# A change to a kernel

A Trainium2 kernel in raw Bass. Each change is traced through the code before it is run; then its result is given, and at the end why.

## The inputs

The reference program's inputs, by name, type and shape:

~~~text
x: float32 [64, 64, 128]
ctx_1024: float32 [64, 64, 128]
itok_BxS2_0_2047: int32 [64, 64]
mask_BxSxS2_bf1: bool [64, 64, 64]
g_xattn: float32 [4]
g_ffn: float32 [4]
L0_xattn_Wq: float32 [128, 128]
L0_xattn_bq: float32 [128]
L0_xattn_Wk: float32 [128, 128]
L0_xattn_bk: float32 [128]
L0_xattn_Wv: float32 [128, 128]
L0_xattn_bv: float32 [128]
L0_xattn_Wo: float32 [128, 128]
L0_xattn_bo: float32 [128]
L0_ffn_w_gate: int32 [384, 128]
L0_ffn_w_up: int32 [384, 128]
L0_ffn_w_down: int32 [128, 384]
L1_xattn_Wk: float32 [128, 128]
L1_xattn_bk: float32 [128]
L1_xattn_Wq: float32 [128, 128]
L1_xattn_bq: float32 [128]
L1_xattn_Wv: float32 [128, 128]
L1_xattn_bv: float32 [128]
L1_xattn_Wo: float32 [128, 128]
L1_xattn_bo: float32 [128]
L1_ffn_router_w: float32 [128, 8]
L1_ffn_router_b: float32 [8]
L1_ffn_w1: float32 [8, 128, 256]
L1_ffn_w2: float32 [8, 128, 256]
L1_ffn_w3: float32 [8, 256, 128]
L2_xattn_W_q: float32 [128, 128]
L2_xattn_b_q: float32 [128]
L2_xattn_W_k: float32 [128, 128]
L2_xattn_b_k: float32 [128]
L2_xattn_W_v: float32 [128, 128]
L2_xattn_b_v: float32 [128]
L2_xattn_W_o: float32 [128, 128]
L2_xattn_b_o: float32 [128]
L2_ffn_w_fc: float32 [512, 128]
L2_ffn_b_fc: float32 [512]
L2_ffn_w_proj: float32 [128, 512]
L2_ffn_b_proj: float32 [128]
L3_xattn_Wq: float32 [128, 128]
L3_xattn_bq: float32 [128]
L3_xattn_Wk: float32 [128, 128]
L3_xattn_bk: float32 [128]
L3_xattn_Wv: float32 [128, 128]
L3_xattn_bv: float32 [128]
L3_xattn_Wo: float32 [128, 128]
L3_xattn_bo: float32 [128]
L3_ffn_gate_w: float32 [512, 128]
L3_ffn_up_w: float32 [512, 128]
L3_ffn_down_w: float32 [128, 512]
L3_ffn_s_in: float32 [1]
L3_ffn_s_in_down: float32 [1]
~~~

## The kernel

This version passes the check below. Parts that the changes do not touch are left out, as marked.

~~~python
from contextlib import ExitStack
import concourse.bass as bass
from concourse import mybir
F32 = mybir.dt.float32
BF16 = mybir.dt.bfloat16
I32 = mybir.dt.int32
U32 = mybir.dt.uint32
U8 = mybir.dt.uint8
ALU = mybir.AluOpType
ACT = mybir.ActivationFunctionType
AX = mybir.AxisListType
P = 128
B, S, D = 64, 64, 128
T = B * S // P
NS = 2
IT = T // NS
H, HD = 16, 8
RG, HL = 4, 4
VW = HD + 1
SCALE = HD ** -0.5
MASKED = 2.0 ** 100
F0, F0C = 384, 3
E, CAP, EH = 8, 1024, 256
HALF = CAP // 2
SLOTS = E * CAP
F2 = 512
Q32, Q16 = 32, 16
STAGES = 8
LN_AFTER = {0: 0, 1: 1, 2: 2, 4: 3, 5: 4, 6: 5}
C_ID, C_TRI, C_ONE, C_DUP, C_CAUSAL = 0, 128, 256, 384, 512
C_PAR, C_PAIR, C_REV, C_EPS, C_HALF = 576, 578, 580, 588, 590
C_END = 591
def flamingo(nc, x_d, ctx_d, mask_d, gx_d, gf_d, attn_d, f0_d, moe_d, f2_d, f3_d, const_d, out_d):
    def attention_order(eng, half):
        half(0, 0, 0, None, None, None)
        half(1, 0, 1, 0, None, None)
        half(0, 1, 1, 0, 0, None)
        with eng.Fori(0, IT - 2) as j:
            half(1, j + 1, j + 2, j + 1, j, j)
            half(0, j + 2, j + 2, j + 1, j + 1, j)
        half(1, IT - 1, None, IT - 1, IT - 2, IT - 2)
        half(0, None, None, IT - 1, IT - 1, IT - 2)
        half(1, None, None, None, IT - 1, IT - 1)
        half(0, None, None, None, None, IT - 1)
    def ffn_order(eng, half):
        half(1, 0, None, None)
        half(0, 0, 0, None)
        with eng.Fori(0, IT - 1) as j:
            half(1, j + 1, j, j)
            half(0, j + 1, j + 1, j)
        half(1, None, IT - 1, IT - 1)
        half(0, None, None, IT - 1)
    with ExitStack() as stack:
        def sb(name, shape, dt=F32):
            return stack.enter_context(nc.sbuf_tensor(name, shape, dt))
        def sem(name):
            return stack.enter_context(nc.semaphore(name))
        def sems(name):
            return [sem(f"{name}{s}") for s in range(NS)]
        slots_d = [nc.dram_tensor(f"slots{k}", [SLOTS, D], F32, kind="Internal").ap() for k in range(2)]
        eo_d = nc.dram_tensor("expert_out", [SLOTS, D], F32, kind="Internal").ap()
# ... lines 62 to 64 left out
        parity = cst[:, C_PAR:C_PAR + 2]
        pair = cst[:, C_PAIR:C_PAIR + 2]
# ... lines 67 to 69 left out
        ident_b = sb("ident_b", [P, P], BF16)
# ... lines 71 to 86 left out
        bq, bk, bv = ([sb(f"b{n}{l}", [D, 1]) for l in range(4)] for n in "qkv")
        bo = [sb(f"bo{l}", [1, D]) for l in range(4)]
        bkp = [sb(f"bkp{l}", [D, 2]) for l in range(4)]
# ... lines 90 to 100 left out
        wT = sb("wT", [P, 5, F2], BF16)
# ... lines 102 to 116 left out
        kT = [sb(f"kT{s}", [D, 2, P]) for s in range(NS)]
        vbd = [sb(f"vbd{s}", [P, 2 * H * VW]) for s in range(NS)]
        qbd = [sb(f"qbd{s}", [D, P, 2]) for s in range(NS)]
        rowmax = [sb(f"rowmax{s}", [P, H]) for s in range(NS)]
        sm = [sb(f"sm{s}", [P, 2 * 512]) for s in range(NS)]
        pr = [sb(f"pr{s}", [P, 2, 512]) for s in range(NS)]
# ... lines 123 to 152 left out
        ga = [[sm[s][:, k * HALF:(k + 1) * HALF] for k in range(2)] for s in range(NS)]
        us, gg, gT = pr, hid, qa
        ps = stack.enter_context(nc.psum_tensor("ps", [P, 8, 512], F32))
        def bank(s, n):
            return ps[:, 4 * s + n, :]
        def bank_b(s, n):
            return ps[:, 4 * s + n, :].bitcast(BF16)
        const_in, x_in, ctx_in = sem("const_in"), sem("x_in"), sem("ctx_in")
        attn_in, small_in, w0_in, blk_in, mask_in = (sem(n) for n in ("attn_in", "small_in", "w0_in", "blk_in", "mask_in"))
        dve_prep, pe_prep, act_prep, pool_prep = (sem(n) for n in ("dve_prep", "pe_prep", "act_prep", "pool_prep"))
        ctxT_psum, ctxT_ready = sem("ctxT_psum"), sem("ctxT_ready")
        wt_psum, wt_ready = sem("wt_psum"), sem("wt_ready")
        wq_ready, wamax_ready, prep_step, y_bias_ready = sem("wq_ready"), sem("wamax_ready"), sem("prep_step"), sem("y_bias_ready")
        zero_set, zero_done = sem("zero_set"), sem("zero_done")
        rstd_first, rstd_moe = sem("rstd_first"), sem("rstd_moe")
        stats0, mv0 = sem("stats0"), sem("mv0")
        xn_ready, xnT_psum, xnT_ready, y_ready, x_done = (sems(n) for n in ("xn_ready", "xnT_psum", "xnT_ready", "y_ready", "x_done"))
        stats_ready, aggr_ready, mv_ready, rstd_ready = (sems(n) for n in ("stats_ready", "aggr_ready", "mv_ready", "rstd_ready"))
        x_biased = sems("x_biased")
        ctxt_ready, kv_psum, kv_ready, q_psum, qbd_ready = (sems(n) for n in ("ctxt_ready", "kv_psum", "kv_ready", "q_psum", "qbd_ready"))
        s_psum, rowmax_ready, sm_ready, smT_psum, p_ready = (sems(n) for n in ("s_psum", "rowmax_ready", "sm_ready", "smT_psum", "p_ready"))
        o_psum, rden_ready, o_ready, oT_psum, oT_ready = (sems(n) for n in ("o_psum", "rden_ready", "o_ready", "oT_psum", "oT_ready"))
        gu_psum, gate_ready, h0_ready = (sems(n) for n in ("gu_psum", "gate_ready", "h0_ready"))
        quant_x, quant_h, xq_ready, h_psum, hid_ready, hq_ready, hqT_psum, hqT_ready = (sems(n) for n in (
            "quant_x", "quant_h", "xq_ready", "h_psum", "hid_ready", "hq_ready", "hqT_psum", "hqT_ready"))
        xn_kept = sem("xn_kept")
        route_step, oh_ready, e_ready, count_psum, rows_ready = (sem(n) for n in (
            "route_step", "oh_ready", "e_ready", "count_psum", "rows_ready"))
        sent = sem("sent")
        ew_in = [sem(f"ew_in{p}") for p in range(2)]
        slots_in, g_ready, gT_psum, gT_ready, uv_psum, us_ready, hm_ready, hT_ready, eo_psum, eo_ready, eo_stored = (
            sems(n) for n in ("slots_in", "g_ready", "gT_psum", "gT_ready", "uv_psum", "us_ready", "hm_ready", "hT_ready",
                              "eo_psum", "eo_ready", "eo_stored"))
        GG = 4
# ... lines 187 to 191 left out
        def _(sp):
# ... lines 193 to 197 left out
            for l in range(4):
                for dst, src in zip((wq, wk, wv, wo), attn_d[l][0:4]):
                    sp.dma_start(dst[l][:, :], src).then_inc(attn_in, 16)
                for dst, src in zip((bq, bk, bv), attn_d[l][4:7]):
                    sp.dma_start(dst[l][:, :], src.rearrange("(p a) -> p a", a=1)).then_inc(attn_in, 16)
                sp.dma_start(bo[l][:, :], attn_d[l][7].rearrange("(a n) -> a n", a=1)).then_inc(attn_in, 16)
            for n in range(2):
# ... lines 205 to 217 left out
            def load_weights(p, e):
                for n in range(2):
                    sp.dma_start(ew[p][:, n, :], moe_d[2 + n].rearrange("e d h -> d e h")[:, bass.ds(e, 1), :].rearrange("d e h -> d (e h)")
                                 ).then_inc(ew_in[p], 16)
                sp.dma_start(ew[p][:, 2, :].rearrange("p (c d) -> p c d", d=D),
                             moe_d[4].rearrange("e (c p) d -> p (e c) d", p=P)[:, bass.ds(2 * e, 2), :]).then_inc(ew_in[p], 16)
            def load_slots(s, e):
                for k in range(2):
                    sp.dma_start(ga[s][k].rearrange("p (c d) -> p c d", d=D),
                                 slots_d[k].rearrange("(n p) d -> p n d", p=P)[:, bass.ds(8 * e + 4 * s, 4), :]).then_inc(slots_in[s], 16)
            def store_eo(s, e):
                sp.wait_ge(eo_ready[s], e + 2)
                sp.dma_start(eo_d.rearrange("(n p) d -> p n d", p=P)[:, bass.ds(8 * e + 4 * s, 4), :],
                             eo_sb[:, bass.ds((2 * e + s) * HALF, HALF)].rearrange("p (c d) -> p c d", d=D)).then_inc(eo_stored[s], 16)
# ... lines 232 to 236 left out
            def expert(e, p, more_slots, more_weights):
                if more_slots:
                    for s in range(NS):
                        sp.wait_ge(gT_psum[s], e + 1)
                        load_slots(s, e + 1)
                if more_weights:
                    for s in range(NS):
                        sp.wait_ge(eo_psum[s], e + 1)
                    load_weights(p, e + 2)
                for s in range(NS):
                    store_eo(s, e)
# ... lines 248 to 260 left out
        def _(pe):
# ... lines 262 to 270 left out
            for l in range(4):
                last = nc.tensor.matmul(ps[0:1, 2, l * D:(l + 1) * D], bv[l][:, :], wo[l][:, :], start=True, stop=True)
            last.then_inc(pe_prep, 1)
            pe.wait_ge(dve_prep, 1)
            for n in range(3):
                for c in range(F0C):
                    last = nc.tensor.transpose(ps[:, 3 + n, c * P:(c + 1) * P], w_rawf[:, n, c, :], ident)
            last.then_inc(pe_prep, 1)
            pe.wait_ge(y_bias_ready, 4)
            for l in range(4):
                last = nc.tensor.matmul(ps[:, 2, l * D:(l + 1) * D], one_row, y_bias[l][:, :], start=True, stop=True)
            last.then_inc(pe_prep, 1)
            for n in range(5):
                pe.wait_ge(wq_ready, n + 1)
                if n >= 2:
                    pe.wait_ge(wt_ready, n - 1)
                for c in range(4):
                    last = nc.tensor.transpose(bank_b(1, 2 + n % 2)[:, c * P:(c + 1) * P], w_q[:, n, c * P:(c + 1) * P], ident_b[:, :])
                last.then_inc(wt_psum, 1)
            pe.wait_ge(wt_ready, 5)
            pe.wait_ge(ctxT_ready, T // 4)
            pe.wait_ge(dve_prep, 3)
            def turn_xn(k, i, s):
                pe.wait_ge(xn_ready[s], IT * k + i + 1)
                nc.tensor.transpose(bank(s, 0)[:, 0:P], xn[s][:, :], ident).then_inc(xnT_psum[s], 1)
            def turn_xq(k, i, s):
                pe.wait_ge(xq_ready[s], IT * (k // 7) + i + 1)
                nc.tensor.transpose(bank_b(s, 0)[:, 0:P], xq[s][:, :], ident_b[:, :]).then_inc(xnT_psum[s], 1)
            def attention(l):
                k = 2 * l
                def half(x, new, ahead, other, old, oldest):
                    y = 1 - x
                    if new is not None:
                        turn_xn(k, new, x)
                        pe.wait_ge(ctxt_ready[x], IT * l + new + 1)
                        nc.tensor.matmul(bank(x, 1)[:, 0:P], wk[l][:, :], ctxt[x][:, :, 0, :], start=True, stop=True)
                        for b in range(2):
                            twice = ctxt[x][:, b, :, :].rearrange("d r q -> d (r q)")
                            last = nc.tensor.matmul(bank(x, 1)[:, (1 + b) * P:(2 + b) * P], twice, wv[l][:, :], start=True, stop=True)
                        last.then_inc(kv_psum[x], 1)
                        pe.wait_ge(xnT_ready[x], IT * k + new + 1)
                        nc.tensor.matmul(bank(x, 0)[:, P:2 * P], wq[l][:, :], xnT[x][:, :], start=True, stop=True).then_inc(q_psum[x], 1)
                    if other is not None:
                        pe.wait_ge(sm_ready[y], IT * l + other + 1)
                        for b in range(2):
                            for r in range(RG):
                                c = (2 * r + b) * P
                                last = nc.tensor.transpose(bank(y, b)[:, r * P:(r + 1) * P], sm[y][:, c:c + P], ident)
                        last.then_inc(smT_psum[y], 1)
                    if old is not None:
                        pe.wait_ge(o_ready[x], IT * l + old + 1)
                        nc.tensor.transpose(bank(y, 3)[:, 0:P], o_sb[x][:, :], ident).then_inc(oT_psum[x], 1)
                    if new is not None:
                        pe.wait_ge(qbd_ready[x], IT * l + new + 1)
                        pe.wait_ge(kv_ready[x], IT * l + new + 1)
                        if oldest is not None:
                            pe.wait_ge(x_done[y], IT * k + oldest + 1)
                        for b in range(2):
                            for r in range(RG):
                                if b == 0 and l == 1:
                                    lowered = amask[:, bass.ds((new * NS + x) * 2 * S, 2 * S)].rearrange("q (b k) -> q b k", b=2).unsqueeze(2).broadcast_to([S, 2, 2, S])
                                    nc.tensor.matmul(bank(x, r)[:, 0:4 * S], dup_b[:, :], lowered, start=True, stop=False, skip_group_check=True)
                                rows = slice(32 * r, 32 * r + 32)
                                last = nc.tensor.matmul(bank(x, r)[:, 2 * b * S:(2 * b + 2) * S],
                                                        qbd[x][rows, b * S:(b + 1) * S, :].rearrange("d q h -> d (q h)"),
                                                        kT[x][rows, :, b * S:(b + 1) * S], start=(l != 1), stop=True, skip_group_check=True,
                                                        tile_position=(32 * r, 0))
                        last.then_inc(s_psum[x], 1)
                    if old is not None:
                        pe.wait_ge(oT_ready[x], IT * l + old + 1)
                        nc.tensor.matmul(bank(y, 3)[:, P:2 * P], oT[x][:, :], wo[l][:, :], start=True, stop=True).then_inc(y_ready[x], 1)
                    if other is not None:
                        pe.wait_ge(p_ready[y], IT * l + other + 1)
                        for b in range(2):
                            for r in range(RG):
                                heads = vbd[y][:, b * H * VW + r * 4 * VW:b * H * VW + (r + 1) * 4 * VW].rearrange("p (a h w) -> p a h w", a=2, h=2)
                                dst = bank(y, 2)[b * S:(b + 1) * S, r * 4 * VW:(r + 1) * 4 * VW].rearrange("p (a h w) -> p a h w", a=2, h=2)
                                probs = pr[y][:, b, r * P:(r + 1) * P].rearrange("p (q h) -> p h q", h=2)
                                for h2 in range(2):
                                    last = nc.tensor.matmul(dst[:, :, h2, :], probs[:, h2, :], heads[:, :, h2, :], start=True, stop=True,
                                                            skip_group_check=True)
                        last.then_inc(o_psum[y], 1)
                attention_order(pe, half)
            attention(0)
            def ffn0(x, ahead, now, last_one):
                y = 1 - x
                if ahead is not None:
                    turn_xn(1, ahead, y)
                if now is not None:
                    pe.wait_ge(xnT_ready[x], IT * 1 + now + 1)
                    for n in range(2):
                        for c in range(F0C):
                            last = nc.tensor.matmul(bank(x, 1 + n)[:, c * P:(c + 1) * P], w0T[:, n, c, :], xnT[x][:, :], start=True, stop=True)
                    last.then_inc(gu_psum[x], 1)
                if last_one is not None:
                    pe.wait_ge(h0_ready[y], last_one + 1)
                    for c in range(F0C):
                        last = nc.tensor.matmul(bank(y, 3)[:, P:2 * P], hid[y][:, c * P:(c + 1) * P], w0T[:, 2, c, :], start=(c == 0), stop=(c == F0C - 1))
                    last.then_inc(y_ready[y], 1)
            ffn_order(pe, ffn0)
            attention(1)
            def router(x, ahead, now, last_one):
                if ahead is not None:
                    turn_xn(3, ahead, 1 - x)
                if now is not None:
                    pe.wait_ge(xnT_ready[x], IT * 3 + now + 1)
                    nc.tensor.matmul(bank(x, 3)[:, 0:E], xnT[x][:, :], rw[:, :], start=True, stop=False)
                    nc.tensor.matmul(bank(x, 3)[:, 0:E], one_row, rb[:, :], start=False, stop=True).then_inc(y_ready[x], 1)
            ffn_order(pe, router)
            pe.wait_ge(oh_ready, 2)
            for k in range(2):
                nc.tensor.matmul(ps[:, 0, k * T * E:(k + 1) * T * E], tri, oh[:, k, :], start=True, stop=True)
                last = nc.tensor.matmul(ps[:, 1, k * T * E:(k + 1) * T * E], ones, oh[:, k, :], start=True, stop=True)
            last.then_inc(count_psum, 1)
            pe.wait_ge(rows_ready, 1)
            with pe.Fori(0, E // 2) as j:
                for p in range(2):
                    e = 2 * j + p
                    for s in range(NS):
                        pe.wait_ge(g_ready[s], e + 1)
                        for c in range(4):
                            last = nc.tensor.transpose(bank(s, 0)[:, c * P:(c + 1) * P], gg[s][:, c * P:(c + 1) * P], ident)
                        last.then_inc(gT_psum[s], 1)
                    pe.wait_ge(ew_in[p], 48 * (j + 1))
                    for s in range(NS):
                        pe.wait_ge(gT_ready[s], e + 1)
                        pe.wait_ge(eo_ready[s], e + 1)
                        for c in range(2):
                            nc.tensor.matmul(bank(s, (1, 3)[c]), ew[p][:, 1, c * P:(c + 1) * P], gT[s][:, :], start=True, stop=True)
                            nc.tensor.matmul(bank(s, (2, 0)[c]), ew[p][:, 0, c * P:(c + 1) * P], gT[s][:, :], start=True, stop=True
                                             ).then_inc(uv_psum[s], 1)
                    for s in range(NS):
# ... lines 403 to 411 left out
            def blockwise(k, wide, down):
                f = k // 7
                def half(x, ahead, now, last_one):
                    y = 1 - x
                    if last_one is not None:
                        pe.wait_ge(hq_ready[y], IT * f + last_one + 1)
                        for c in range(4):
                            last = nc.tensor.transpose(bank_b(y, 0)[:, P + c * P:P + (c + 1) * P], hq[y][:, c * P:(c + 1) * P], ident_b[:, :])
                        last.then_inc(hqT_psum[y], 1)
                    if now is not None:
                        pe.wait_ge(xnT_ready[x], IT * k + now + 1)
                        for n, w in enumerate(wide):
                            last = nc.tensor.matmul(bank(x, 1 + n), xqT[x][:, :], wT[:, w, :], start=True, stop=(f == 1))
                        if f == 0:
                            last = nc.tensor.matmul(bank(x, 1), ones_b[0:3, :], bias3[:, 0:F2], start=False, stop=True)
                        last.then_inc(h_psum[x], 1)
                    if last_one is not None:
                        pe.wait_ge(hqT_ready[y], IT * f + last_one + 1)
                        for c in range(4):
                            last = nc.tensor.matmul(bank(y, 3)[:, P:2 * P], hqT[y][:, c * P:(c + 1) * P], wT[:, down, c * P:(c + 1) * P],
                                                    start=(c == 0), stop=(c == 3 and f == 1))
                        if f == 0:
                            last = nc.tensor.matmul(bank(y, 3)[:, P:2 * P], ones_b[0:3, :], bias3[:, F2:F2 + D], start=False, stop=True)
                        last.then_inc(y_ready[y], 1)
                    if ahead is not None:
                        turn_xq(k, ahead, y)
# ... lines 438 to 442 left out
        def _(act):
            act.dma_start(g_sb[:, 0:4], gx_d.rearrange("(a n) -> a n", a=1).broadcast_to([P, 4])).then_inc(small_in, 16)
            act.dma_start(g_sb[:, 4:8], gf_d.rearrange("(a n) -> a n", a=1).broadcast_to([P, 4])).then_inc(small_in, 16)
            act.dma_start(rw[:, :], moe_d[0]).then_inc(small_in, 16)
            act.dma_start(rb[:, :], moe_d[1].rearrange("(a n) -> a n", a=1)).then_inc(small_in, 16)
            act.dma_start(brow[:, 0:F2], f2_d[1].rearrange("(a n) -> a n", a=1).broadcast_to([3, F2])).then_inc(small_in, 16)
            act.dma_start(brow[:, F2:F2 + D], f2_d[3].rearrange("(a n) -> a n", a=1).broadcast_to([3, D])).then_inc(small_in, 16)
            for n in range(2):
                act.dma_start(s_io[:, n:n + 1], f3_d[3 + n].rearrange("(a n) -> a n", a=1).broadcast_to([P, 1])).then_inc(small_in, 16)
            act.wait_ge(small_in, 16 * 8)
            nc.scalar.activation(tg[:, :], g_sb[:, :], ACT.Tanh).then_inc(act_prep, 1)
            for g in range(T // 4):
                act.wait_ge(ctxT_psum, g + 1)
                nc.scalar.activation(ctxT[:, 4 * g * P:4 * (g + 1) * P], ps[:, g % 2, :], ACT.Copy).then_inc(ctxT_ready, 1)
            for n in range(5):
                act.wait_ge(wt_psum, n + 1)
                nc.scalar.activation(wT[:, n, :], bank_b(1, 2 + n % 2)[:, 0:F2], ACT.Copy).then_inc(wt_ready, 1)
            def empty_xnT(k, i, s):
                act.wait_ge(xnT_psum[s], IT * k + i + 1)
                nc.scalar.activation(xnT[s][:, :], bank(s, 0)[:, 0:P], ACT.Copy).then_inc(xnT_ready[s], 1)
            def attention(l):
                k = 2 * l
                def half(x, new, ahead, other, old, oldest):
                    y = 1 - x
                    if new is not None:
                        empty_xnT(k, new, x)
                        act.wait_ge(kv_psum[x], IT * l + new + 1)
                        for a in range(2):
                            nc.scalar.activation(kT[x][:, a, :], bank(x, 1)[:, 0:P], ACT.Identity, scale=pair[:, a:a + 1], bias=bkp[l][:, a:a + 1])
                        for a in range(2):
                            part = slice(a * S, (a + 1) * S)
                            dst = vbd[x][part, :].rearrange("p (r a h w) -> p a r h w", a=2, h=2, w=VW)[:, a, :, :, 0:HD]
                            src = bank(x, 1)[part, P:3 * P].rearrange("p (r a h w) -> p a r h w", a=2, h=2, w=HD)[:, a, :, :, :]
                            last = nc.scalar.activation(dst, src, ACT.Copy)
                        last.then_inc(kv_ready[x], 1)
                    if old is not None:
                        act.wait_ge(oT_psum[x], IT * l + old + 1)
                        nc.scalar.activation(oT[x][:, :], bank(y, 3)[:, 0:P], ACT.Copy).then_inc(oT_ready[x], 1)
                    if other is not None:
                        act.wait_ge(smT_psum[y], IT * l + other + 1)
                        nc.scalar.activation(pr[y][:, :, :], ps[:, 4 * y:4 * y + 2, :], ACT.Exp, scale=SCALE).then_inc(p_ready[y], 1)
                attention_order(act, half)
            def load_table(func):
                nc.scalar.activation(g_sb[:, 0:1], tg[:, 0:1], func)
            act.wait_ge(dve_prep, 3)
            attention(0)
            def ffn0(x, ahead, now, last_one):
                if ahead is not None:
                    empty_xnT(1, ahead, 1 - x)
                if now is not None:
                    act.wait_ge(gu_psum[x], now + 1)
                    nc.scalar.activation(gate[x][:, 0:F0], bank(x, 1)[:, 0:F0], ACT.Silu, scale=1.0 / 127.0).then_inc(gate_ready[x], 1)
            load_table(ACT.Silu)
            ffn_order(act, ffn0)
            load_table(ACT.Exp)
            attention(1)
            def router(x, ahead, now, last_one):
                if ahead is not None:
                    empty_xnT(3, ahead, 1 - x)
            ffn_order(act, router)
            act.wait_ge(e_ready, 1)
            nc.scalar.activation(ge[:, 0, :], ge[:, 1, :], ACT.Exp).then_inc(e_ready, 1)
            load_table(ACT.Gelu_apprx_tanh)
            with act.Fori(0, E) as e:
                for s in range(NS):
                    act.wait_ge(gT_psum[s], e + 1)
                    nc.scalar.activation(gT[s][:, :], bank(s, 0), ACT.Copy).then_inc(gT_ready[s], 1)
                for s in range(NS):
                    for c in range(2):
                        act.wait_ge(uv_psum[s], 2 * e + c + 1)
                        nc.scalar.activation(us[s][:, c, :], bank(s, (1, 3)[c]), ACT.Copy).then_inc(us_ready[s], 1)
                for s in range(NS):
                    for c in range(2):
                        act.wait_ge(hm_ready[s], 2 * e + c + 1)
                        nc.scalar.activation(hT[s][:, c, :], us[s][:, c, :], ACT.Gelu_apprx_tanh).then_inc(hT_ready[s], 1)
            load_table(ACT.Exp)
            attention(2)
            def blockwise(k):
                f = k // 7
                def half(x, ahead, now, last_one):
                    y = 1 - x
                    if last_one is not None:
                        act.wait_ge(hqT_psum[y], IT * f + last_one + 1)
                        nc.scalar.activation(hqT[y][:, :], bank_b(y, 0)[:, P:P + F2], ACT.Copy).then_inc(hqT_ready[y], 1)
                    if now is not None:
                        act.wait_ge(h_psum[x], IT * f + now + 1)
                        if f == 0:
                            nc.scalar.activation(hid[x][:, :], bank(x, 1), ACT.Gelu).then_inc(hid_ready[x], 1)
                        else:
                            nc.scalar.activation(gate[x][:, :], bank(x, 1), ACT.Silu, scale=unscale[:, 0:1]).then_inc(gate_ready[x], 1)
                    if ahead is not None:
                        act.wait_ge(xnT_psum[y], IT * k + ahead + 1)
                        nc.scalar.activation(xqT[y][:, :], bank_b(y, 0)[:, 0:P], ACT.Copy).then_inc(xnT_ready[y], 1)
                ffn_order(act, half)
# ... lines 537 to 543 left out
        def _(pool):
            nc.gpsimd.memset(zero, 0.0).then_inc(zero_set, 1)
            for s in range(NS):
                nc.gpsimd.memset(vbd[s][:, :], 0.0).then_inc(pool_prep, 1)
            pool.wait_ge(pool_prep, NS)
            for s in range(NS):
# ... lines 550 to 556 left out
            nc.gpsimd.tensor_tensor(rstd_all[:, :], mv_all[:, :].rearrange("p (t c) -> p c t", c=2)[:, 1, :],
                                    neg_half.broadcast_to([P, T]), ALU.pow).then_inc(rstd_first, 1)
            pool.wait_ge(ctxT_ready, T // 4)
            def lay_context(s, t):
                src = ctxT[:, bass.ds(t * P, P)].rearrange("d (b q) -> d b q", b=2).unsqueeze(2).broadcast_to([D, 2, 2, S])
                nc.gpsimd.tensor_copy(ctxt[s][:, :, :, :], src).then_inc(ctxt_ready[s], 1)
            nc.gpsimd.tensor_copy(ctxT[:, T * P:(T + NS) * P], ctxT[:, 0:NS * P]).then_inc(pool_prep, 1)
            for s in range(NS):
                lay_context(s, s)
            pool.wait_ge(pool_prep, NS + 2 * NS + 1)
            def rstd(k, i, s):
                t = i * NS + s
                pool.wait_ge(mv_ready[s], IT * LN_AFTER[k] + i + 1)
                nc.gpsimd.tensor_tensor(rstd_all[:, bass.ds(t, 1)], mv_all[:, bass.ds(2 * t + 1, 1)], neg_half, ALU.pow).then_inc(rstd_ready[s], 1)
            def attention(l):
                def half(x, new, ahead, other, old, oldest):
                    if new is not None:
                        xt = x_sb[:, bass.ds((new * NS + x) * D, D)]
                        pool.wait_ge(xn_ready[x], IT * 2 * l + new + 1)
                        nc.gpsimd.tensor_tensor(xt, xt, y_bias_b[l][:, :], ALU.add).then_inc(x_biased[x], 1)
                        pool.wait_ge(kv_psum[x], IT * l + new + 1)
                        lay_context(x, new * NS + NS + x)
                    if oldest is not None:
                        rstd(2 * l, oldest, 1 - x)
                def half_without_rstd(x, new, ahead, other, old, oldest):
                    half(x, new, ahead, other, old, None)
                attention_order(pool, half if 2 * l in LN_AFTER else half_without_rstd)
            pool.wait_ge(dve_prep, 3)
            attention(0)
            def after_ffn(k):
                def half(x, ahead, now, last_one):
                    if last_one is not None:
                        rstd(k, last_one, 1 - x)
                return half
# ... lines 591 to 600 left out
            with pool.Fori(0, E) as e:
                for s in range(NS):
                    pool.wait_ge(slots_in[s], 32 * (e + 1))
                    nc.gpsimd.tensor_tensor(gg[s][:, :], ga[s][0], ga[s][1], ALU.add).then_inc(g_ready[s], 1)
            for s in range(NS):
                pool.wait_ge(eo_stored[s], 16 * E)
# ... lines 607 to 612 left out
            nc.gpsimd.tensor_tensor(rstd_all[:, :], mv_all[:, :].rearrange("p (t c) -> p c t", c=2)[:, 1, :],
                                    neg_half.broadcast_to([P, T]), ALU.pow).then_inc(rstd_moe, 1)
            attention(2)
            ffn_order(pool, after_ffn(5))
            attention(3)
        @block.vector
        def _(dve):
            v = nc.vector
            prep = [0]
            def then(ins):
                prep[0] += 1
                ins.then_inc(prep_step, 1)
                dve.wait_ge(prep_step, prep[0])
# ... lines 626 to 631 left out
            dve.wait_ge(blk_in, 16 * 5)
            v.tensor_reduce(w_max[:, :], w_blk[:, 2:5, :], AX.X, ALU.max, apply_absolute_value=True).then_inc(dve_prep, 1)
            dve.wait_ge(x_in, 16)
            with dve.Fori(0, T) as t:
# ... lines 636 to 638 left out
                dve.wait_ge(stats0, 2 * t + 2)
                v.tensor_tensor(mv_all[:, bass.ds(2 * t, 2)], mv[0][:, :], eps2, ALU.add).then_inc(mv0, 1)
            def block_quant(src, dst, nb, s, step, at, done):
                amax, big_c = qs[s][:, 0, 0:nb], qs[s][:, 1, 0:nb]
                s3, t3 = src.rearrange("p (n w) -> p n w", w=Q32), qa[s][:, 0:nb * Q32].rearrange("p (n w) -> p n w", w=Q32)
                wide_c = big_c.unsqueeze(2).broadcast_to([P, nb, Q32])
                v.tensor_reduce(amax, s3, AX.X, ALU.max, apply_absolute_value=True).then_inc(step, 1)
                dve.wait_ge(step, at + 1)
                v.tensor_scalar(big_c.bitcast(I32), amax.bitcast(I32), 0x7F800000, None, ALU.bitwise_and).then_inc(step, 1)
                dve.wait_ge(step, at + 2)
                v.tensor_scalar(big_c, big_c, 2.0 ** -126, 1.5 * 2.0 ** 20, ALU.max, ALU.mult).then_inc(step, 1)
                dve.wait_ge(step, at + 3)
                v.tensor_tensor(t3, s3, wide_c, ALU.add).then_inc(step, 1)
                dve.wait_ge(step, at + 4)
                v.tensor_tensor(dst.rearrange("p (n w) -> p n w", w=Q32), t3, wide_c, ALU.subtract).then_inc(done, 1)
            def fp4_quant(src, dst, nb, gs, s, step, at, done):
                sc, c, sc8, inv = (qs[s][:, n, 0:nb] for n in range(4))
                def three(a):
                    return a.rearrange("p (n w) -> p n w", w=Q16)
                def wide(a):
                    return a.unsqueeze(2).broadcast_to([P, nb, Q16])
                r, m = qa[s][:, 0:nb * Q16], qb_[s][:, 0:nb * Q16]
                v.tensor_reduce(sc, three(src), AX.X, ALU.max, apply_absolute_value=True).then_inc(step, 1)
                dve.wait_ge(step, at + 1)
                v.tensor_scalar(sc, sc, 1.0 / 6.0, gs, ALU.mult, ALU.mult).then_inc(step, 1)
# ... lines 664 to 669 left out
                dve.wait_ge(step, at + 5)
                v.tensor_tensor(sc, sc, c, ALU.add).then_inc(step, 1)
                dve.wait_ge(step, at + 6)
                v.tensor_tensor(sc8, sc, c, ALU.subtract).then_inc(step, 1)
# ... lines 674 to 687 left out
                dve.wait_ge(step, at + 14)
                v.tensor_tensor(r, r, m, ALU.add).then_inc(step, 1)
                dve.wait_ge(step, at + 15)
                v.tensor_tensor(r, r, m, ALU.subtract).then_inc(step, 1)
                dve.wait_ge(step, at + 16)
                v.tensor_tensor(three(dst), three(r), wide(sc8), ALU.mult).then_inc(done, 1)
            dve.wait_ge(small_in, 16 * 8)
            for n in range(2):
# ... lines 696 to 724 left out
            for l in range(4):
                v.tensor_tensor(y_bias[l][:, :], ps[0:1, 2, l * D:(l + 1) * D], bo[l][:, :], ALU.add).then_inc(y_bias_ready, 1)
                v.tensor_scalar(bkp[l][:, :], pair, bk[l][:, :], None, ALU.mult)
            dve.wait_ge(pe_prep, 3)
# ... lines 729 to 734 left out
            def norm(k, i, s):
                t = i * NS + s
                if k == 0:
                    dve.wait_ge(rstd_first, 1)
                elif k == 4:
                    dve.wait_ge(rstd_moe, 1)
                else:
                    dve.wait_ge(rstd_ready[s], IT * LN_AFTER[k - 1] + i + 1)
                mean, rs = mv_all[:, bass.ds(2 * t, 1)], rstd_all[:, bass.ds(t, 1)]
                v.tensor_scalar(xn[s][:, :], x_sb[:, bass.ds(t * D, D)], mean, rs, ALU.subtract, ALU.mult).then_inc(xn_ready[s], 1)
                if k == 3:
                    v.tensor_scalar(xn_all[:, bass.ds(t * D, D)], x_sb[:, bass.ds(t * D, D)], mean, rs, ALU.subtract, ALU.mult).then_inc(xn_kept, 1)
            def residual(k, i, s, gain, through):
                t = i * NS + s
                xt = x_sb[:, bass.ds(t * D, D)]
                dve.wait_ge(y_ready[s], IT * k + i + 1)
                v.scalar_tensor_tensor(xt, bank(through, 3)[:, P:2 * P], gain, xt, ALU.mult, ALU.add).then_inc(x_done[s], 1)
            def statistics(k, i, s):
                if k not in LN_AFTER:
                    return
                t = i * NS + s
                n = IT * LN_AFTER[k] + i + 1
                dve.drain()
                v.bn_stats(bst[s][:, :], x_sb[:, bass.ds(t * D, D)]).then_inc(stats_ready[s], 1)
                dve.drain()
                v.bn_aggr(mv[s][:, :], bst[s][:, :]).then_inc(aggr_ready[s], 1)
                dve.wait_ge(aggr_ready[s], n)
                v.tensor_tensor(mv_all[:, bass.ds(2 * t, 2)], mv[s][:, :], eps2, ALU.add).then_inc(mv_ready[s], 1)
            def attention(l):
                k = 2 * l
                def half(x, new, ahead, other, old, oldest):
                    y = 1 - x
                    if old is not None:
                        n = IT * l + old + 1
                        dve.wait_ge(o_psum[x], n)
                        o3 = bank(x, 2)[:, 0:H * VW].rearrange("p (h w) -> p h w", w=VW)
                        v.reciprocal(rden[x][:, :], o3[:, :, HD]).then_inc(rden_ready[x], 1)
                        dve.wait_ge(rden_ready[x], n)
                        v.tensor_tensor(o_sb[x][:, :].rearrange("p (h w) -> p h w", w=HD), o3[:, :, 0:HD],
                                        rden[x][:, :].unsqueeze(2).broadcast_to([P, H, HD]), ALU.mult).then_inc(o_ready[x], 1)
                    if new is not None:
                        dve.wait_ge(q_psum[x], IT * l + new + 1)
                        v.scalar_tensor_tensor(qbd[x][:, :, :], bank(x, 0)[:, P:2 * P].unsqueeze(2).broadcast_to([D, P, 2]), bq[l][:, :],
                                               parity.unsqueeze(1).broadcast_to([D, P, 2]), ALU.add, ALU.mult).then_inc(qbd_ready[x], 1)
                    if oldest is not None:
                        dve.wait_ge(x_biased[y], IT * l + oldest + 1)
                        residual(k, oldest, y, tg[:, l:l + 1], x)
                        statistics(k, oldest, y)
                    if ahead is not None:
                        norm(k, ahead, y)
                    if new is not None:
                        n = IT * l + new + 1
                        dve.wait_ge(s_psum[x], n)
                        sc = ps[:, 4 * x:4 * x + 4, 0:4 * S].rearrange("p r (g k) -> p r g k", k=S)
                        v.tensor_reduce(rowmax[x][:, :].rearrange("p (r g) -> p r g", r=RG), sc, AX.X, ALU.max).then_inc(rowmax_ready[x], 1)
                        dve.wait_ge(rowmax_ready[x], n)
                        v.tensor_tensor(sm[x][:, :].rearrange("p (r g k) -> p r g k", r=RG, k=S), sc,
                                        rowmax[x][:, :].rearrange("p (r g) -> p r g", r=RG).unsqueeze(3).broadcast_to([P, RG, 4, S]),
                                        ALU.subtract).then_inc(sm_ready[x], 1)
                norm(k, 0, 0)
                attention_order(dve, half)
            attention(0)
            def ffn0(x, ahead, now, last_one):
                y = 1 - x
                if ahead is not None:
                    norm(1, ahead, y)
                if last_one is not None:
                    residual(1, last_one, y, tg0_127[:, :], y)
                    statistics(1, last_one, y)
                if now is not None:
                    dve.wait_ge(gate_ready[x], now + 1)
                    v.scalar_tensor_tensor(hid[x][:, 0:F0], bank(x, 2)[:, 0:F0], 1.0 / 127.0, gate[x][:, 0:F0], ALU.mult, ALU.mult).then_inc(h0_ready[x], 1)
            ffn_order(dve, ffn0)
            attention(1)
            def router(x, ahead, now, last_one):
                if ahead is not None:
                    norm(3, ahead, 1 - x)
                if now is not None:
                    dve.wait_ge(y_ready[x], IT * 3 + now + 1)
                    v.tensor_copy(sc_all[:, bass.ds((now * NS + x) * E, E)], bank(x, 3)[:, 0:E]).then_inc(x_done[x], 1)
# ... lines 815 to 818 left out
            def link(ins):
                steps[0] += 1
                ins.then_inc(route_step, 1)
                dve.wait_ge(route_step, steps[0])
            def te(a):
                return a.rearrange("p (t e) -> p t e", e=E)
            def over_e(a):
                return a.unsqueeze(2).broadcast_to([P, T, E])
# ... lines 827 to 866 left out
            link(v.tensor_tensor(valid[:, :, :], valid[:, :, :], gk[:, :, :], ALU.mult))
            v.tensor_tensor(wx[:, :], valid[:, 0, :], valid[:, 1, :], ALU.add).then_inc(rows_ready, 1)
            for s in range(NS):
                dve.sem_inc(eo_ready[s], 1)
# ... lines 871 to 880 left out
            for g in range(T // GG):
                dve.wait_ge(got_in[g], 16 * 2 * GG)
                for t in range(g * GG, (g + 1) * GG):
                    xt = x_sb[:, t * D:(t + 1) * D]
                    v.scalar_tensor_tensor(xt, xn_all[:, t * D:(t + 1) * D], wx[:, t:t + 1], xt, ALU.mult, ALU.add).then_inc(mix_step, 1)
                    for k in range(2):
                        m += 1
                        dve.wait_ge(mix_step, m)
                        v.scalar_tensor_tensor(xt, got[:, k, t, :], gk[:, k, t:t + 1], xt, ALU.mult, ALU.add).then_inc(mix_step, 1)
                    m += 1
                    dve.wait_ge(mix_step, m)
# ... lines 892 to 895 left out
                    dve.wait_ge(stats0, n + 2)
                    v.tensor_tensor(mv_all[:, 2 * t:2 * t + 2], mv[0][:, :], eps2, ALU.add).then_inc(mv0, 1)
            attention(2)
            def ffn2(x, ahead, now, last_one):
                y = 1 - x
                if ahead is not None:
                    norm(5, ahead, y)
                    dve.wait_ge(xn_ready[y], IT * 5 + ahead + 1)
                    block_quant(xn[y][:, :], xq[y][:, :], D // Q32, y, quant_x[y], 4 * ahead, xq_ready[y])
                if last_one is not None:
                    residual(5, last_one, y, tg[:, 6:7], y)
                    statistics(5, last_one, y)
                if now is not None:
                    dve.wait_ge(hid_ready[x], now + 1)
                    block_quant(hid[x][:, :], hq[x][:, :], F2 // Q32, x, quant_h[x], 4 * now, hq_ready[x])
            ffn_order(dve, ffn2)
            attention(3)
            def ffn3(x, ahead, now, last_one):
                y = 1 - x
                if ahead is not None:
# ... lines 916 to 927 left out
_ATTN = [[f"L{l}_xattn_{n}" for n in (
# ... lines 929 to 931 left out
_MOE = ["L1_ffn_router_w", "L1_ffn_router_b", "L1_ffn_w1", "L1_ffn_w2", "L1_ffn_w3"]
_F2 = ["L2_ffn_w_fc", "L2_ffn_b_fc", "L2_ffn_w_proj", "L2_ffn_b_proj"]
_F3 = ["L3_ffn_gate_w", "L3_ffn_up_w", "L3_ffn_down_w", "L3_ffn_s_in", "L3_ffn_s_in_down"]
_OUT = (64, 64, 128)
# ... lines 936 to 950 left out
def kernel(**inputs):
# ... lines 952 to 956 left out
    def give(name, a):
        a = np.ascontiguousarray(a)
        if a.dtype == np.bool_:
            a = a.view(np.uint8)
        arrays[f"in_{name}"] = a
        return nc.dram_tensor(f"in_{name}", a.shape, mybir.dt.from_np(a.dtype), kind="ExternalInput").ap()
    def group(names):
        return [give(n, inputs[n]) for n in names]
# ... lines 965 to 968 left out
    out = nc.dram_tensor("out", _OUT, F32, kind="ExternalOutput").ap()
# ... lines 970 to 973 left out
~~~

## The check

Each version is built for the chip and then run in the instruction-level simulator with its race detector on. The run must end, and the outputs must be finite and agree with the reference within bounds. A version can fail by a data race, a semaphore race, a deadlock, NaN or inf, wrong values, a read of memory that it has not written, or a refusal by the build. The simulator fills memory that was never written with NaN and refuses most reads of bytes that still belong to an earlier tile.

## Change 1, to the kernel above

~~~diff
--- before.py
+++ after.py
@@ -25,6 +25,7 @@
 SLOTS = E * CAP
 F2 = 512
 Q32, Q16 = 32, 16
+WARM_UP = 16
 STAGES = 8
 LN_AFTER = {0: 0, 1: 1, 2: 2, 4: 3, 5: 4, 6: 5}
 C_ID, C_TRI, C_ONE, C_DUP, C_CAUSAL = 0, 128, 256, 384, 512
@@ -169,7 +170,7 @@
         xn_ready, xnT_psum, xnT_ready, y_ready, x_done = (sems(n) for n in ("xn_ready", "xnT_psum", "xnT_ready", "y_ready", "x_done"))
         stats_ready, aggr_ready, mv_ready, rstd_ready = (sems(n) for n in ("stats_ready", "aggr_ready", "mv_ready", "rstd_ready"))
         x_biased = sems("x_biased")
-        ctxt_ready, kv_psum, kv_ready, q_psum, qbd_ready = (sems(n) for n in ("ctxt_ready", "kv_psum", "kv_ready", "q_psum", "qbd_ready"))
+        ctxt_ready, kv_psum, k_ready, v_ready, q_psum, qbd_ready = (sems(n) for n in ("ctxt_ready", "kv_psum", "k_ready", "v_ready", "q_psum", "qbd_ready"))
         s_psum, rowmax_ready, sm_ready, smT_psum, p_ready = (sems(n) for n in ("s_psum", "rowmax_ready", "sm_ready", "smT_psum", "p_ready"))
         o_psum, rden_ready, o_ready, oT_psum, oT_ready = (sems(n) for n in ("o_psum", "rden_ready", "o_ready", "oT_psum", "oT_ready"))
         gu_psum, gate_ready, h0_ready = (sems(n) for n in ("gu_psum", "gate_ready", "h0_ready"))
@@ -290,6 +291,9 @@
             pe.wait_ge(wt_ready, 5)
             pe.wait_ge(ctxT_ready, T // 4)
             pe.wait_ge(dve_prep, 3)
+            def warm_up(to):
+                for _ in range(WARM_UP):
+                    nc.tensor.matmul(to, ident_b[:, :], wT[:, 0, :], start=True, stop=True)
             def turn_xn(k, i, s):
                 pe.wait_ge(xn_ready[s], IT * k + i + 1)
                 nc.tensor.transpose(bank(s, 0)[:, 0:P], xn[s][:, :], ident).then_inc(xnT_psum[s], 1)
@@ -300,6 +304,8 @@
                 k = 2 * l
                 def half(x, new, ahead, other, old, oldest):
                     y = 1 - x
+                    if old is not None:
+                        pe.wait_ge(p_ready[x], IT * l + old + 1)
                     if new is not None:
                         turn_xn(k, new, x)
                         pe.wait_ge(ctxt_ready[x], IT * l + new + 1)
@@ -310,7 +316,20 @@
                         last.then_inc(kv_psum[x], 1)
                         pe.wait_ge(xnT_ready[x], IT * k + new + 1)
                         nc.tensor.matmul(bank(x, 0)[:, P:2 * P], wq[l][:, :], xnT[x][:, :], start=True, stop=True).then_inc(q_psum[x], 1)
+                    if old is not None:
+                        if oldest is None:
+                            warm_up(bank(x, 2))
+                        for b in range(2):
+                            for r in range(RG):
+                                heads = vbd[x][:, b * H * VW + r * 4 * VW:b * H * VW + (r + 1) * 4 * VW].rearrange("p (a h w) -> p a h w", a=2, h=2)
+                                dst = bank(x, 2)[b * S:(b + 1) * S, r * 4 * VW:(r + 1) * 4 * VW].rearrange("p (a h w) -> p a h w", a=2, h=2)
+                                probs = pr[x][:, b, r * P:(r + 1) * P].rearrange("p (q h) -> p h q", h=2)
+                                for h2 in range(2):
+                                    last = nc.tensor.matmul(dst[:, :, h2, :], probs[:, h2, :], heads[:, :, h2, :], start=True, stop=True,
+                                                            skip_group_check=True)
+                        last.then_inc(o_psum[x], 1)
                     if other is not None:
+                        pe.wait_ge(v_ready[y], IT * l + other + 1)
                         pe.wait_ge(sm_ready[y], IT * l + other + 1)
                         for b in range(2):
                             for r in range(RG):
@@ -322,7 +341,7 @@
                         nc.tensor.transpose(bank(y, 3)[:, 0:P], o_sb[x][:, :], ident).then_inc(oT_psum[x], 1)
                     if new is not None:
                         pe.wait_ge(qbd_ready[x], IT * l + new + 1)
-                        pe.wait_ge(kv_ready[x], IT * l + new + 1)
+                        pe.wait_ge(k_ready[x], IT * l + new + 1)
                         if oldest is not None:
                             pe.wait_ge(x_done[y], IT * k + oldest + 1)
                         for b in range(2):
@@ -339,17 +358,6 @@
                     if old is not None:
                         pe.wait_ge(oT_ready[x], IT * l + old + 1)
                         nc.tensor.matmul(bank(y, 3)[:, P:2 * P], oT[x][:, :], wo[l][:, :], start=True, stop=True).then_inc(y_ready[x], 1)
-                    if other is not None:
-                        pe.wait_ge(p_ready[y], IT * l + other + 1)
-                        for b in range(2):
-                            for r in range(RG):
-                                heads = vbd[y][:, b * H * VW + r * 4 * VW:b * H * VW + (r + 1) * 4 * VW].rearrange("p (a h w) -> p a h w", a=2, h=2)
-                                dst = bank(y, 2)[b * S:(b + 1) * S, r * 4 * VW:(r + 1) * 4 * VW].rearrange("p (a h w) -> p a h w", a=2, h=2)
-                                probs = pr[y][:, b, r * P:(r + 1) * P].rearrange("p (q h) -> p h q", h=2)
-                                for h2 in range(2):
-                                    last = nc.tensor.matmul(dst[:, :, h2, :], probs[:, h2, :], heads[:, :, h2, :], start=True, stop=True,
-                                                            skip_group_check=True)
-                        last.then_inc(o_psum[y], 1)
                 attention_order(pe, half)
             attention(0)
             def ffn0(x, ahead, now, last_one):
@@ -357,6 +365,8 @@
                 if ahead is not None:
                     turn_xn(1, ahead, y)
                 if now is not None:
+                    if last_one is None:
+                        warm_up(bank(x, 3))
                     pe.wait_ge(xnT_ready[x], IT * 1 + now + 1)
                     for n in range(2):
                         for c in range(F0C):
@@ -383,6 +393,7 @@
                 last = nc.tensor.matmul(ps[:, 1, k * T * E:(k + 1) * T * E], ones, oh[:, k, :], start=True, stop=True)
             last.then_inc(count_psum, 1)
             pe.wait_ge(rows_ready, 1)
+            warm_up(ps[:, 7, :])
             with pe.Fori(0, E // 2) as j:
                 for p in range(2):
                     e = 2 * j + p
@@ -468,19 +479,22 @@
                         empty_xnT(k, new, x)
                         act.wait_ge(kv_psum[x], IT * l + new + 1)
                         for a in range(2):
-                            nc.scalar.activation(kT[x][:, a, :], bank(x, 1)[:, 0:P], ACT.Identity, scale=pair[:, a:a + 1], bias=bkp[l][:, a:a + 1])
+                            last = nc.scalar.activation(kT[x][:, a, :], bank(x, 1)[:, 0:P], ACT.Identity, scale=pair[:, a:a + 1], bias=bkp[l][:, a:a + 1])
+                        last.then_inc(k_ready[x], 1)
+                        if old is not None:
+                            act.wait_ge(o_psum[x], IT * l + old + 1)
                         for a in range(2):
                             part = slice(a * S, (a + 1) * S)
                             dst = vbd[x][part, :].rearrange("p (r a h w) -> p a r h w", a=2, h=2, w=VW)[:, a, :, :, 0:HD]
                             src = bank(x, 1)[part, P:3 * P].rearrange("p (r a h w) -> p a r h w", a=2, h=2, w=HD)[:, a, :, :, :]
                             last = nc.scalar.activation(dst, src, ACT.Copy)
-                        last.then_inc(kv_ready[x], 1)
+                        last.then_inc(v_ready[x], 1)
+                    if other is not None:
+                        act.wait_ge(smT_psum[y], IT * l + other + 1)
+                        nc.scalar.activation(pr[y][:, :, :], ps[:, 4 * y:4 * y + 2, :], ACT.Exp, scale=SCALE).then_inc(p_ready[y], 1)
                     if old is not None:
                         act.wait_ge(oT_psum[x], IT * l + old + 1)
                         nc.scalar.activation(oT[x][:, :], bank(y, 3)[:, 0:P], ACT.Copy).then_inc(oT_ready[x], 1)
-                    if other is not None:
-                        act.wait_ge(smT_psum[y], IT * l + other + 1)
-                        nc.scalar.activation(pr[y][:, :, :], ps[:, 4 * y:4 * y + 2, :], ACT.Exp, scale=SCALE).then_inc(p_ready[y], 1)
                 attention_order(act, half)
             def load_table(func):
                 nc.scalar.activation(g_sb[:, 0:1], tg[:, 0:1], func)
@@ -764,6 +778,10 @@
                 k = 2 * l
                 def half(x, new, ahead, other, old, oldest):
                     y = 1 - x
+                    if new is not None:
+                        dve.wait_ge(q_psum[x], IT * l + new + 1)
+                        v.scalar_tensor_tensor(qbd[x][:, :, :], bank(x, 0)[:, P:2 * P].unsqueeze(2).broadcast_to([D, P, 2]), bq[l][:, :],
+                                               parity.unsqueeze(1).broadcast_to([D, P, 2]), ALU.add, ALU.mult).then_inc(qbd_ready[x], 1)
                     if old is not None:
                         n = IT * l + old + 1
                         dve.wait_ge(o_psum[x], n)
@@ -772,10 +790,6 @@
                         dve.wait_ge(rden_ready[x], n)
                         v.tensor_tensor(o_sb[x][:, :].rearrange("p (h w) -> p h w", w=HD), o3[:, :, 0:HD],
                                         rden[x][:, :].unsqueeze(2).broadcast_to([P, H, HD]), ALU.mult).then_inc(o_ready[x], 1)
-                    if new is not None:
-                        dve.wait_ge(q_psum[x], IT * l + new + 1)
-                        v.scalar_tensor_tensor(qbd[x][:, :, :], bank(x, 0)[:, P:2 * P].unsqueeze(2).broadcast_to([D, P, 2]), bq[l][:, :],
-                                               parity.unsqueeze(1).broadcast_to([D, P, 2]), ALU.add, ALU.mult).then_inc(qbd_ready[x], 1)
                     if oldest is not None:
                         dve.wait_ge(x_biased[y], IT * l + oldest + 1)
                         residual(k, oldest, y, tg[:, l:l + 1], x)
~~~

### Trace

1. Hunks in order.
 - `WARM_UP = 16` is a constant.
 - `kv_ready` is replaced by two semaphore pairs, `k_ready` and `v_ready`.
 - PE gains `warm_up(to)`, which runs 16 matmuls of `ident_b` by `wT[:, 0, :]`.
 - PE `half` gains a wait on `p_ready[x]` at its top.
 - The PV block moves from the end of the y half to after q of the x half. It writes bank(x,2), reads `vbd[x]` and `pr[x]`, and has one warm-up in front.
 - PE waits on `v_ready[y]` before the `sm` transposes.
 - The wait before the scores becomes `k_ready[x]`.
 - The old PV block goes, and its `p_ready[y]` wait with it.
 - Warm-ups are added in `ffn0` on bank(x,3) and before the expert loop on `ps[:, 7, :]`.
 - ACT increments `k_ready` after kT, waits on `o_psum[x]` before V, then increments `v_ready`. Exp moves ahead of the oT copy.
 - DVE forms `qbd` before it consumes `o_psum`.

2. Warm-up operands. `ident_b` is bf16 [128,128], and `wT[:, 0, :]` is bf16 [128,512]. The output is 512 fp32 columns, one 2 KiB bank, in PSUM. `wT` was written before PE passed `wt_ready >= 5`, and the earlier bf16 transposes already read `ident_b`. Legal and initialised.

3. Warm-up targets.
 - In attention, `old` set with `oldest` None occurs in `half(0, 1, 1, 0, 0, None)`, so the target is bank(0,2). The scores there were read by DVE before `sm_ready[0]` reached 1. PE waited for that value in `half(1,0,1,0,...)`.
 - In `ffn0` the target is bank(0,3) at `half(0,0,0,None)`. Its last reader is the residual through bank 3 in the last attention half. DVE runs that before `norm(1, 0, 0)`, and PE has passed that norm's `xn_ready[0]`.
 - `ps[:, 7, :]` is bank(1,3). The router copies that read it come before `rows_ready` on DVE.
 - All three close. The real matmuls follow on PE, whose matmuls complete in program order.

4. Does the moved PV get its inputs? Take `half(0,1,1,0,0,None)`. PE waits `p_ready[0] >= 1`. ACT raised it in `half(1,0,1,0,...)` through Exp with y=0, after `v_ready[0]` reached 1. So `pr[0]` and `vbd[0]` are written. Next PE overwrites banks (0,0) and (0,1) with the transposed xn and K/V. Exp, the reader of the transposed scores there, ended before `p_ready[0]`. The wait at the top closes this.

5. Can V overwrite `vbd[x]` under PV? ACT waits `o_psum[x] >= old + 1` before the V copies, with the same x and the same counts. At the middle trip `half(1, j+1, j+2, j+1, j, j)` both sides use `j + 1` past the layer base. Closed. For `pr[y]`, Exp waits `smT_psum[y]`. PE issues those transposes after the PV of y from the half before, and matmuls complete in order. Closed.

6. Is there a cycle? In `half(1, j+1, ...)` PE goes p, xn transpose, K/V, q, PV, transposes of `sm[0]`, oT transpose, scores, y.
 - ACT goes xnT, kT, `o_psum`, V, Exp, oT: the order in which PE feeds it.
 - DVE goes `q_psum`, `o_psum`, residual, norm, scores: also PE's order. Its residual needs `y_ready` from the half before.
 - The tail `half(0, None, None, IT-1, IT-1, IT-2)` waits `p_ready[0] >= IT`, raised in the half before, where `other` is IT-1.
 - No cycle appears.

7. bank(x,2): DVE reads the PV output and then raises `o_ready[x]`. PE waits for it before its scores write bank(x,2). Closed by `pe.wait_ge(o_ready[x], IT * l + old + 1)`.

8. bank(x,1) around the split semaphore. V is projected by
 `nc.tensor.matmul(bank(x, 1)[:, (1 + b) * P:(2 + b) * P], ...)`, which fills columns 128 to 383. ACT reads them through
 `src = bank(x, 1)[part, P:3 * P]`, after `last.then_inc(k_ready[x], 1)`. The scores go to `bank(x, r)[:, 2 * b * S:(2 * b + 2) * S]`. For r=1 that is bank(x,1), columns 0 to 127 for b=0 and 128 to 255 for b=1. Does anything hold the scores until the V copies have read?

9. First call, `half(0,0,0,None,None,None)` with l=0. PE issues the xn transpose, K, two V matmuls (`kv_psum[0]` = 1) and q (`q_psum[0]` = 1). `old` and `other` are None, so PE goes straight to `qbd_ready[0] >= 1` and `k_ready[0] >= 1`.
 - `qbd_ready` comes from DVE after `q_psum[0]`. That chain reaches ACT only through `xnT_ready[0]`, which ACT raises before kT.
 - `k_ready[0]` fires at the end of the second kT copy. The two V copies, on partitions 0-63 and 64-127, are still to come on ACT.
 - `oldest` is None, so `x_done` adds nothing.
 - PE then writes r=0, b=0 and directly after it r=1, b=0 into bank 1, then r=1, b=1 into columns 128-255, which hold V.
 - `v_ready[0] >= 1` is first waited for in the next half, `half(1,0,1,0,...)`, after these scores are issued.

10. Could a later wait already cover it in a middle half? In `half(1, j+1, ...)` the waits before the scores are `p_ready[1]` (old), `v_ready[0]` (the other side), `sm_ready[0]`, `o_ready[1]` (old, from PV), `qbd_ready[1]`, `k_ready[1]` and `x_done[0]`. None follows ACT's V copies of the new item. The added `v_ready[y]` guards the `sm` transposes into bank(y,1), one half too late for the scores. The suspicion stands in every half with `new` set.

11. Nature of the fault. PE writes and ACT reads the same bank, the same partitions and, for b=1, the same bytes, with no order between them. The Trainium skill's PSUM page says two engines on one bank and quadrant at once raise a collision, even at disjoint columns. So the b=0 matmul also conflicts with the V read. If the scores land first, V for `vbd` takes score values, which would be wrong but comes after the race.

12. The remaining reads of the split: kT's read of bank(x,1) columns 0-127 is covered by `k_ready[x]`. The `qbd` read of bank(x,0) is covered by `qbd_ready[x]`. The moved DVE block keeps its wait and its counts.

13. Forecast: the semaphores count correctly, the operands are legal and the warm-ups are ordered. The first fault to be met is the unordered pair in bank(0,1) in the very first attention half: the score matmuls against ACT's V copies. It exists on every run of that half and should be reported as a data race, ahead of any comparison of values.

Verdict before the run: it fails with a data race (chance of passing: 4 in 100).

### Result

The version failed with a data race.

~~~text
PsumBankConflict: PSUM bank conflict (core 0): PE WRITE(ps) and the earlier Activation READ(ps) both use PSUM bank 1, partitions 0-31, and nothing orders them: the earlier instruction is Activation instruction #26 and engine PE is only synchronized with Activation instructions through #25.
Prior Instruction I-2207 : ACT Activation out=[dt.float32@vbd0_set:[[288, 64], [36, 8], [9, 2], [1, 8]]] in=[dt.float32@ps_set+640:[[4096, 64], [32, 8], [1, 16]], 0, 1, 0] func=ActivationFunctionType.Copy 
Current Instruction I-405 :  PE Matmult out=[dt.float32@ps_set+512:[[4096, 128], [1, 128]]] in=[dt.float32@kT0_set+8192:[[256, 32], [128, 2], [1, 64]], dt.float32@qbd0_set+8192:[[256, 32], [1, 128]]] start_tensor_calc=True stop_tensor_calc=True tile_size=(32, 128) tile_position=(32, 0) 
~~~

## Trying a fix

Steps 8 and 9 found this fault: the unordered write is the matmul at `tile_position=(32, 0)`, r=1, into bank 1, and the read at `ps_set+640` is Activation instruction #26, the first V copy. `k_ready[0]` synchronizes PE only through #25, so the scores also need `v_ready[x]`.

~~~diff
--- before.py
+++ after.py
@@ -343,4 +343,5 @@
                         pe.wait_ge(qbd_ready[x], IT * l + new + 1)
                         pe.wait_ge(k_ready[x], IT * l + new + 1)
+                        pe.wait_ge(v_ready[x], IT * l + new + 1)
                         if oldest is not None:
                             pe.wait_ge(x_done[y], IT * k + oldest + 1)
~~~

The wait puts both V copies before every score matmul into bank(x,1), in every half with `new` set. ACT raises `v_ready[x]` once per item, so the count matches `k_ready[x]`. The copies need only `kv_psum[x]` and `o_psum[x]`, and PE issues both groups earlier in the half, so no cycle arises. The remaining risk is a second fault behind this one in the moved PV block, the exchanged Exp and oT copies, or a left-out line. Chance of passing: 89 in 100.

The patched version passed the check.

The run confirms that the added wait cures the reported race and that no further fault shows in the simulator; the patched version was not run on a chip. It gives up overlapping scores with V copies, also for r = 0, 2 and 3, whose banks the V copies do not read, and leaves the `k_ready[x]` and `v_ready[y]` waits on PE needless. The forecast's "The copies need only `kv_psum[x]` and `o_psum[x]`" is false: `empty_xnT(k, new, x)`, ahead of them on ACT, waits for `xnT_psum[x]`.

## Why change 1 failed

The deciding rule stands in both the message and the Trainium skill's PSUM page: two engines on one bank and quadrant must be ordered, whatever the columns. Before the change the single `kv_ready[x]`, raised after the last V copy, gave that order. By that page an overlap on a chip raises `PSUM_COLLISION`, and readers mostly get wrong data; the b = 1 scores also overwrite V's columns, so the result can be wrong on a chip too.

The trace in hindsight. The trace's forecast was right, and steps 8 and 9 decided it. Step 10 is incomplete as a list: "the waits before the scores are" seven, but `xn_ready[1]`, `ctxt_ready[1]` and `xnT_ready[1]` also stand there, making ten. None of the three follows the V copies of the new item, so its conclusion holds. The patched version keeps the warm-ups, the moved PV and the reordered Exp, so for the simulator it settles the doubts of steps 3 to 7. Wrong values from the b = 1 overlap in step 11 were not seen, since the run stopped at the race.

To carry over. When one completion semaphore is split in two, list every read and write that the old increment followed. Then check that each later access of another engine that conflicts with one of them is still ordered after it, by a new increment or by another chain. In PSUM, an access to the same bank and quadrant conflicts even in other columns.
